# A change to a kernel

A Trainium2 kernel in raw Bass. Each change is traced through the code before it is run; then its result is given, and at the end why.

## The inputs

The reference program's inputs, by name, type and shape:

~~~text
x: float32 [8192, 128]
adj: float32 [8192, 8192]
L0_gnn_W: float32 [128, 128]
L0_ffn_gate_w: float32 [128, 8]
L0_ffn_gate_b: float32 [8]
L0_ffn_W1: float32 [8, 128, 256]
L0_ffn_b1: float32 [8, 256]
L0_ffn_W2: float32 [8, 256, 128]
L0_ffn_b2: float32 [8, 128]
L1_gnn_weight: float32 [256, 128]
L1_gnn_bias: float32 [128]
L1_ffn_Wg: float32 [128, 8]
L1_ffn_bg: float32 [8]
L1_ffn_W1: float32 [8, 128, 256]
L1_ffn_b1: float32 [8, 256]
L1_ffn_W2: float32 [8, 256, 128]
L1_ffn_b2: float32 [8, 128]
~~~

## The kernel

This version passes the check below. Parts that the changes do not touch are left out, as marked.

~~~python
from contextlib import ExitStack
import numpy as np
import concourse.bass as bass
from concourse import mybir
F32 = mybir.dt.float32
F32R = mybir.dt.float32r
ALU = mybir.AluOpType
ACT = mybir.ActivationFunctionType
AX = mybir.AxisListType
P = 128
N = 8192
D = 128
E = 8
H = 256
TOPK = 2
PW = 1024
NP = N // PW
JB = N // P
TT = PW // P
CH = 512
CT = CH // P
NC = PW // CH
RING = 4
WT = 2 * E * H // PW
UNITS = NC * E
LEAD = 3
LN_EPS = 1e-5
ROW_TILES = NP * TT * 8
def schedule(product, experts, last_of_layer=False, lead=0):
    at = {}
    def put(pos, what):
        at.setdefault(pos, []).append(what)
    if experts:
        put(-1, ("acc",))
        put(2, ("own",))
        put(4, ("graph_out",))
        put(12, ("turn",))
        put(15, ("gate",))
        put(21, ("weights_turn",))
        for u in range(UNITS):
            put(23 + 2 * u, ("unit", u))
        end = 55 if last_of_layer else 57
        put(55, ("drain", UNITS - 2))
        put(end, ("drain", UNITS - 1))
        put(55 if last_of_layer else 59, ("add", NC - 1))
    if last_of_layer:
        for p in range(NP - 1):
            for half in range(NC):
                put(8 * p + 4 * half - 1 - (0 if p + half == 0 else 3), ("next", p, half))
        for half in range(NC):
            put(55, ("next", NP - 1, half))
    tiles = range(JB) if product else ()
    for pos in range(-LEAD - 4, JB + LEAD):
        if product and 0 <= pos < JB:
            yield ("tile", pos)
        for what in at.get(pos - lead, ()) if pos < JB - 1 or not product else ():
            yield what
        if product and pos == JB - 1:
            for late in range(pos - lead, JB):
                yield from at.get(late, ())
            return
class Steps:
    def __init__(self, eng, sem):
        self.eng, self.sem, self.done, self.shift = eng, sem, 0, None
    def loop(self, var, first, per, times):
        self.shift, self.start, self.per, self.times = (var - first) * per, self.done, per, times
    def end_loop(self):
        assert self.done == self.start + self.per, (self.done - self.start, self.per)
        self.done, self.shift = self.start + self.per * self.times, None
    def wait(self, ins):
        ins.then_inc(self.sem, 1)
        self.done += 1
        self.eng.wait_ge(self.sem, self.done if self.shift is None else self.shift + self.done)
def two_layers(nc, x, adj_rows, adj_cols, w_gnn0, w_gnn1_own, w_gnn1_agg, bias_gnn1, w_experts,
               b1, b2, w_gate, b_gate, ident_in, select_in, below_in, out):
    ctx = ExitStack()
    with ctx:
        def sb(name, shape, dt=F32):
            return ctx.enter_context(nc.sbuf_tensor(name, shape, dt))
        def sem(name):
            return ctx.enter_context(nc.semaphore(name))
        xs = sb("xs", [P, JB, D])
        y_hi = sb("y_hi", [P, JB, D], F32R)
        y_lo = sb("y_lo", [P, JB, D], F32R)
        raw = sb("raw", [P, RING, PW])
        a_hi = sb("a_hi", [P, RING, PW], F32R)
        a_lo = sb("a_lo", [P, RING, PW], F32R)
# ... lines 88 to 95 left out
        turn = sb("turn", [P, CT, D])
# ... lines 97 to 103 left out
        gate = sb("gate", [P, 2 * E])
# ... lines 105 to 112 left out
        below = sb("below", [P, E * E])
        sums = sb("sums", [P, TT, 8])
        d_is = sb("d_is", [P, JB])
        deg = sb("deg", [P, TT])
        stats = sb("stats", [P, TT, 6])
        mv = sb("mv", [P, TT, 2])
        rstd = sb("rstd", [P, TT])
        rscale = sb("rscale", [P, TT])
        pad = sb("pad", [P, 1])
        minus_half = sb("minus_half", [P, TT])
        lg = sb("lg", [P, TT, E])
        pr = sb("pr", [P, TT, E])
        top = sb("top", [P, TT])
        inv = sb("inv", [P, TT])
        rank = sb("rank", [P, TT, E])
# ... lines 128 to 132 left out
        cmp_gt = act[:, 0, :].rearrange("p (t a b) -> p t a b", t=TT, a=E)
        cmp_eq = act[:, 1, :].rearrange("p (t a b) -> p t a b", t=TT, a=E)
        acc = ctx.enter_context(nc.psum_tensor("acc", [P, NC, CH], F32))
        hid = ctx.enter_context(nc.psum_tensor("hid", [P, 2, CH], F32))
        cwb = ctx.enter_context(nc.psum_tensor("cwb", [P, CH], F32))
        yps = ctx.enter_context(nc.psum_tensor("yps", [P, CH], F32))
        mix = ctx.enter_context(nc.psum_tensor("mix", [P, NC, CH], F32))
# ... lines 140 to 144 left out
        row_sum_act = sem("row_sum_act")
        row_sum_dve = sem("row_sum_dve")
        w_hi_made = sem("w_hi_made")
        w_lo_made = sem("w_lo_made")
        a_hi_made = sem("a_hi_made")
        a_lo_made = sem("a_lo_made")
        a_used = sem("a_used")
        y_made = sem("y_made")
        y_hi_made = sem("y_hi_made")
        y_lo_made = sem("y_lo_made")
        acc_saved = sem("acc_saved")
        xn_made = sem("xn_made")
        xt_psum = sem("xt_psum")
# ... lines 158 to 164 left out
        exp_made = sem("exp_made")
# ... lines 166 to 172 left out
        g_hi_made = sem("g_hi_made")
        g_lo_made = sem("g_lo_made")
        y_done = sem("y_done")
        y_saved = sem("y_saved")
        out_psum = sem("out_psum")
        out_added = sem("out_added")
        dve_step = sem("dve_step")
        half_set = sem("half_set")
        deg_made = sem("deg_made")
        deg_rooted = sem("deg_rooted")
        next_var = sem("next_var")
        next_rstd = sem("next_rstd")
        token_var = sem("token_var")
        token_rstd = sem("token_rstd")
# ... lines 187 to 191 left out
        def turns(G, layer, again):
            return G * NC if layer == 0 else NC * NP + (G - NP) * 2 * NC + again * NC
        def tile_use(G, jb):
            return ROW_TILES // RING + WT // RING + (G * JB + jb) // RING if isinstance(G, int) \
                else G * (JB // RING) + (ROW_TILES + WT + jb) // RING
        def panel(t, G, layer, n=TT, first=0):
            if isinstance(G, int):
                a = (G - layer * NP) * TT + first
                return t[:, a:a + n]
            return t[:, bass.ds((G - layer * NP) * TT + first, n)]
        block = ctx.enter_context(nc.Block())
        @block.sync
        def _(sp):
            sp.dma_start(xs[:], x).then_inc(x_in, 16)
            for t, src in consts:
                sp.dma_start(t[:], src).then_inc(consts_in, 16)
            def row_tiles(r, first):
                for c in range(8):
                    if not (first and c < RING):
                        sp.wait_ge(row_sum_dve if c % 2 else row_sum_act, r * 4 + (c - RING) // 2 + 1)
                    src = adj_rows[r, c] if isinstance(r, int) else \
                        adj_rows[bass.ds(r, 1), c].rearrange("o p n -> (o p) n")
                    sp.dma_start(raw[:, c % RING], src).then_inc(landed[c % RING], 16)
            row_tiles(0, True)
            with sp.Fori(1, JB) as r:
                row_tiles(r, False)
            def weight_tiles(layer):
                for i in range(WT):
                    if layer == 0:
                        sp.wait_ge(row_sum_dve if i % 2 else row_sum_act, (ROW_TILES - RING + i) // 2 + 1)
                    else:
                        sp.wait_ge(a_lo_made, (NP + 1) * JB - RING + i + 1)
                    sp.dma_start(raw[:, i], w_experts[layer, i]).then_inc(landed[i], 16)
            def col_tiles(G, layer, skip=0):
                for jb in range(JB):
                    if jb >= skip:
                        sp.wait_ge(a_lo_made, G * JB + jb - RING + 1)
                    src = adj_cols[G - layer * NP, jb] if isinstance(G, int) else \
                        adj_cols[bass.ds(G - layer * NP, 1), jb].rearrange("o p n -> (o p) n")
                    sp.dma_start(raw[:, jb % RING], src).then_inc(landed[jb % RING], 16)
            weight_tiles(0)
            sp.wait_ge(w_lo_made, WT)
            col_tiles(0, 0, skip=RING)
            with sp.Fori(1, NP) as G:
                col_tiles(G, 0)
            col_tiles(NP, 1)
            weight_tiles(1)
            sp.wait_ge(w_lo_made, 2 * WT)
            with sp.Fori(NP + 1, 2 * NP) as G:
                col_tiles(G, 1)
            for p in range(NP):
                for c in range(NC):
                    sp.wait_ge(out_added, (NP + p) * NC + c + 1)
                    a = p * TT + c * CT
                    sp.dma_start(out[:, a:a + CT], xs[:, a:a + CT]).then_inc(stored, 16)
            sp.wait_ge(stored, 16 * NP * NC)
        @block.tensor
        def _(pe):
            def three(o, l_hi, l_lo, r_hi, r_lo, start, stop):
                pe.matmul(o, l_hi, r_hi, start=start, stop=False)
                pe.matmul(o, l_hi, r_lo, start=False, stop=False)
                return pe.matmul(o, l_lo, r_hi, start=False, stop=stop)
            def tile(G, layer, jb, first_panel):
                if jb == 0 and not (isinstance(G, int) and G == 0):
                    pe.wait_ge(acc_saved, G)
                if first_panel and jb % CT == 0:
                    pe.wait_ge(y_lo_made, layer * NP * NC + jb // CT + 1)
                pe.wait_ge(a_lo_made, G * JB + jb + 1)
                s = jb % RING
                for hi_or_lo, left in ((a_hi, y_hi), (a_lo, y_hi), (a_hi, y_lo)):
                    for c in range(NC):
                        mm = pe.matmul(acc[:, c], left[:, jb], hi_or_lo[:, s, c * CH:(c + 1) * CH],
                                       start=(jb == 0 and hi_or_lo is a_hi and left is y_hi),
                                       stop=(jb == JB - 1 and left is y_lo))
                mm.then_inc(a_used, 1)
            def turn_chunks(G, layer, again):
                pe.wait_ge(xn_made, turns(G, layer, again) // NC + 1 if isinstance(G, int) else
                           (G + 1 if layer == 0 else (G - NP) * 2 + (NP + again + 1)))
                for c in range(NC):
                    for t in range(CT):
                        mm = pe.transpose(mix[:, c, t * P:(t + 1) * P], xn[:, c * CT + t], ident[:])
                    mm.then_inc(xt_psum, 1)
            def graph_out(G, layer):
                pe.wait_ge(acc_saved, G + 1)
                if layer == 1:
                    pe.wait_ge(xt_lo_made, turns(G, layer, 0) + NC)
                for c in range(NC):
                    for t in range(CT):
                        o = mix[:, c, t * P:(t + 1) * P]
                        col = slice(t * P, (t + 1) * P)
                        if layer == 1:
                            pe.matmul(o, xt_hi[:, c, col], wg1_own_hi[:], start=True, stop=False)
                            pe.matmul(o, xt_hi[:, c, col], wg1_own_lo[:], start=False, stop=False)
                            pe.matmul(o, xt_lo[:, c, col], wg1_own_hi[:], start=False, stop=False)
                        mm = pe.matmul(o, acc_s[:, c, col], (wg1_agg if layer else wg0)[:],
                                       start=(layer == 0), stop=True)
                    mm.then_inc(graph_psum, 1)
            def gates(G, layer):
                pe.wait_ge(xt_lo_made, turns(G, layer, layer) + NC)
                ge = slice(layer * E, (layer + 1) * E)
                for c in range(NC):
                    for t in range(CT):
                        col = slice(t * P, (t + 1) * P)
                        mm = three(mix[:, c, t * E:(t + 1) * E], xt_hi[:, c, col], xt_lo[:, c, col],
                                   gate_hi[:, ge], gate_lo[:, ge], True, True)
                mm.then_inc(gate_psum, 1)
            def weights_turn(G):
                pe.wait_ge(cw_made, G + 1)
                for c in range(NC):
                    for t in range(CT):
                        mm = pe.transpose(mix[0:2 * E, c, t * P:(t + 1) * P],
                                          cw_pair[:, c * CT + t].bitcast(F32), ident[:])
                    mm.then_inc(cwt_psum, 1)
# ... lines 305 to 320 left out
            def add(G, c):
                pe.wait_ge(y_saved, G * NC + c + 1)
                for t in range(CT):
                    mm = pe.transpose(mix[:, c, t * P:(t + 1) * P], turn[:, t], ident[:])
                mm.then_inc(out_psum, 1)
            def unit(G, layer, u):
                c, e = divmod(u, E)
                if u == 0:
                    pe.wait_ge(cwt_made, (G + 1) * NC)
                if u > 0:
                    pe.wait_ge(scaled, (G * UNITS + u) * 2)
                pe.matmul(cwb[:], select_r[:, e:e + 1].broadcast_to([2 * E, P]), cw_t[:, c],
                          start=True, stop=True).then_inc(cwb_psum, 1)
                for half in range(2):
                    if u > 0:
                        pe.wait_ge(gelu_made, (G * UNITS + u - 1) * 2 + half + 1)
                    col = e * H + half * P
                    three(hid[:, half], w_hi[:, col // PW, col % PW:col % PW + P],
                          w_lo[:, col // PW, col % PW:col % PW + P], xt_hi[:, c], xt_lo[:, c],
                          True, True).then_inc(hid_psum, 1)
                if u == 0 and layer == 1:
                    pass
                if u >= 2:
                    second(G, layer, u - 2)
                if u == E + 2:
                    add(G, 0)
            def run(G, product, experts, layer, e_layer, first_panel=False, last=False):
                for what, *n in schedule(product, experts, last):
                    if what == "tile":
                        tile(G, layer, n[0], first_panel)
                    elif what == "own" and e_layer == 1:
                        turn_chunks(G - 1, 1, 0)
                    elif what == "graph_out":
                        graph_out(G - 1, e_layer)
                    elif what == "turn":
                        turn_chunks(G - 1, e_layer, e_layer)
                    elif what == "gate":
                        gates(G - 1, e_layer)
                    elif what == "weights_turn":
                        weights_turn(G - 1)
                    elif what == "unit":
                        unit(G - 1, e_layer, n[0])
                    elif what == "drain":
                        second(G - 1, e_layer, n[0])
                    elif what == "add":
                        add(G - 1, n[0])
# ... lines 367 to 376 left out
        def _(sc):
            def copy(o, i):
                return nc.scalar.activation(o, i, ACT.Copy)
            sc.wait_ge(consts_in, 16 * len(consts))
            copy(select_r[:], select[:])
            for full, hi, _ in splits:
                ins = copy(hi[:], full[:])
            ins.then_inc(consts_hi, 1)
            def next_y(count, p, layer, half):
                sc.wait_ge(y_made, count + 1)
                copy(panel(y_hi, p, layer, CT, half * CT), turn[:]).then_inc(y_hi_made, 1)
            def rows_of(p, first):
                for t in range(TT):
                    for c in range(0, 8, 2):
                        if t == 0 and c == 0 and not first:
                            sc.wait_ge(deg_made, p)
                        s = c % RING
                        sc.wait_ge(landed[s], (p * (TT * 8 // RING) + (t * 8 + c) // RING + 1) * 16)
                        nc.scalar.activation(raw[:, s], raw[:, s], ACT.Copy,
                                             accum_out=sums[:, t, c:c + 1]).then_inc(row_sum_act, 1)
                for half in range(NC):
                    next_y(p * NC + half, p, 0, half)
# ... lines 399 to 401 left out
            def weights(layer):
                for i in range(WT):
                    n = ROW_TILES // RING if layer == 0 else tile_use(NP + 1, 0)
                    sc.wait_ge(landed[i], (n + 1) * 16)
                    copy(w_hi[:, i], raw[:, i]).then_inc(w_hi_made, 1)
            def tile(G, jb, shift):
                s = jb % RING
                sc.wait_ge(landed[s], (tile_use(G, jb) + 1 + shift) * 16)
                if not (isinstance(G, int) and G == 0 and jb < RING):
                    sc.wait_ge(a_used, G * JB + jb - RING + 1)
                copy(a_hi[:, s], raw[:, s]).then_inc(a_hi_made, 1)
            def turned(G, layer, again):
                for c in range(NC):
                    sc.wait_ge(xt_psum, turns(G, layer, again) + c + 1)
                    copy(xt_hi[:, c], mix[:, c]).then_inc(xt_hi_made, 1)
            def unit(G, layer, u):
                for half in range(2):
                    v = (G * UNITS + u) * 2 + half
                    sc.wait_ge(hid_psum, v + 1)
                    if u > 0:
                        sc.wait_ge(g_lo_made, v - 1)
                    nc.scalar.activation(act[:, half], hid[:, half], ACT.Gelu,
                                         bias=eb1[:, layer, (u % E) * 2 + half:(u % E) * 2 + half + 1]
                                         ).then_inc(gelu_made, 1)
                for half in range(2):
                    v = (G * UNITS + u) * 2 + half
                    sc.wait_ge(scaled, v + 1)
                    if u >= 2:
                        sc.wait_ge(y_done, G * UNITS + u - 1)
                    copy(g_hi[:, (2 * u + half) % 4], act[:, half]).then_inc(g_hi_made, 1)
            def save_y(G, c):
                sc.wait_ge(y_done, G * UNITS + (c + 1) * E)
                if c > 0:
                    sc.wait_ge(out_psum, G * NC + c)
                copy(turn[:].rearrange("p t d -> p (t d)"), yps[:]).then_inc(y_saved, 1)
            def run(G, product, experts, layer, e_layer, last=False, shift=0):
                for what, *n in schedule(product, experts, last, LEAD if product else 0):
                    if what == "tile":
                        tile(G, n[0], shift)
                    elif what == "acc":
                        sc.wait_ge(a_used, G * JB)
                        copy(acc_s, acc[:]).then_inc(acc_saved, 1)
                    elif what == "own" and e_layer == 1:
                        turned(G - 1, 1, 0)
                    elif what == "turn":
                        turned(G - 1, e_layer, e_layer)
                    elif what == "gate" and e_layer == 0:
                        sc.wait_ge(logits_made, G)
                        nc.scalar.activation(pr[:], lg[:], ACT.Exp).then_inc(exp_made, 1)
                    elif what == "weights_turn":
                        for c in range(NC):
                            sc.wait_ge(cwt_psum, (G - 1) * NC + c + 1)
                            copy(cw_t[:, c], mix[0:2 * E, c]).then_inc(cwt_made, 1)
                    elif what == "unit":
                        unit(G - 1, e_layer, n[0])
                        if n[0] == E + 1:
                            save_y(G - 1, 0)
                    elif what == "drain" and n[0] == UNITS - 1:
                        save_y(G - 1, 1)
                    elif what == "next":
                        next_y(NP * NC + n[0] * NC + n[1], n[0] + NP, 1, n[1])
            weights(0)
            run(0, True, False, 0, 0)
            with sc.Fori(1, NP) as G:
                run(G, True, True, 0, 0)
            run(NP, True, True, 1, 0, last=True)
# ... lines 468 to 472 left out
        def _(pool):
            def root(t, n, made, done, count):
                pool.wait_ge(made, count + 1)
                nc.gpsimd.tensor_tensor(t[:, 0:n], t[:, 0:n], minus_half[:, 0:n], ALU.pow).then_inc(done, 1)
            def rows_of(p):
                root(deg, TT, deg_made, deg_rooted, p)
                for half in range(NC):
                    root(rstd, CT, next_var, next_rstd, p * NC + half)
            def unit(G, u):
                for half in range(2):
                    v = (G * UNITS + u) * 2 + half
                    pool.wait_ge(g_hi_made, v + 1)
                    s = (2 * u + half) % 4
                    nc.gpsimd.tensor_tensor(g_lo[:, s], act[:, half], g_hi[:, s].bitcast(F32),
                                            ALU.subtract).then_inc(g_lo_made, 1)
            def run(G, last=False):
                for what, *n in schedule(True, True, last, LEAD):
                    if what == "graph_out":
                        root(rstd, TT, token_var, token_rstd, G - 1)
                    elif what == "unit":
                        unit(G - 1, n[0])
                    elif what == "next":
                        root(rstd, CT, next_var, next_rstd, NP * NC + n[0] * NC + n[1])
            nc.gpsimd.memset(minus_half[:], -0.5).then_inc(half_set, 1)
            pool.wait_ge(half_set, 1)
            with pool.Fori(0, NP) as p:
                rows_of(p)
            with pool.Fori(1, NP) as G:
                run(G)
            run(NP, last=True)
            with pool.Fori(NP + 1, 2 * NP + 1) as G:
                run(G)
        @block.vector
        def _(ve):
            v = nc.vector
            steps = Steps(ve, dve_step)
            ve.wait_ge(consts_hi, 1)
            for full, hi, lo in splits:
                ins = v.tensor_tensor(lo[:], full[:], hi[:].bitcast(F32), ALU.subtract)
            ins.then_inc(consts_lo, 1)
            ve.wait_ge(x_in, 16)
            def moments(p, layer, first, n, var_sem, rstd_sem, count):
                v.memset(pad[:], 0.0)
                for t in range(n):
                    ins = v.bn_stats(stats[:, t], panel(xs, p, layer, 1, first + t).rearrange("p o d -> p (o d)"))
                steps.wait(ins)
                v.memset(pad[:], 0.0)
                for t in range(n):
                    ins = v.bn_aggr(mv[:, t], stats[:, t])
                steps.wait(ins)
                v.tensor_scalar(rstd[:, 0:n], mv[:, 0:n, 1], LN_EPS, None, ALU.add).then_inc(var_sem, 1)
                ve.wait_ge(rstd_sem, count + 1)
            def next_y(count, p, layer, half, scale):
                moments(p, layer, half * CT, CT, next_var, next_rstd, count)
                r = rstd
                if scale:
                    steps.wait(v.tensor_tensor(rscale[:, 0:CT], rstd[:, 0:CT],
                                               (d_is[:, half * CT + p * TT:half * CT + p * TT + CT] if isinstance(p, int)
                                                else d_is[:, bass.ds(p * TT + half * CT, CT)]), ALU.mult))
                    r = rscale
                for t in range(CT):
                    ins = v.tensor_scalar(turn[:, t], panel(xs, p, layer, 1, half * CT + t).rearrange("p o d -> p (o d)"),
                                          mv[:, t, 0:1], r[:, t:t + 1], ALU.subtract, ALU.mult)
                ins.then_inc(y_made, 1)
                ve.wait_ge(y_hi_made, count + 1)
                v.tensor_tensor(panel(y_lo, p, layer, CT, half * CT), turn[:],
                                panel(y_hi, p, layer, CT, half * CT).bitcast(F32),
                                ALU.subtract).then_inc(y_lo_made, 1)
                ve.wait_ge(y_lo_made, count + 1)
            def rows_of(p):
                for t in range(TT):
                    for c in range(1, 8, 2):
                        s = c % RING
                        ve.wait_ge(landed[s], (p * (TT * 8 // RING) + (t * 8 + c) // RING + 1) * 16)
                        v.tensor_reduce(sums[:, t, c:c + 1], raw[:, s], AX.X, ALU.add).then_inc(row_sum_dve, 1)
                ve.wait_ge(row_sum_act, (p + 1) * TT * 4)
                ve.wait_ge(row_sum_dve, (p + 1) * TT * 4)
                v.tensor_reduce(deg[:], sums[:], AX.X, ALU.add).then_inc(deg_made, 1)
                ve.wait_ge(deg_rooted, p + 1)
                scale = d_is[:, p * TT:(p + 1) * TT] if isinstance(p, int) else d_is[:, bass.ds(p * TT, TT)]
                steps.wait(v.tensor_copy(scale, deg[:]))
                for half in range(NC):
                    next_y(p * NC + half, p, 0, half, True)
# ... lines 556 to 561 left out
            def weights(layer):
                for i in range(WT):
                    ve.wait_ge(w_hi_made, layer * WT + i + 1)
                    v.tensor_tensor(w_lo[:, i], raw[:, i], w_hi[:, i].bitcast(F32),
                                    ALU.subtract).then_inc(w_lo_made, 1)
            def tile(G, jb):
                s = jb % RING
                ve.wait_ge(a_hi_made, G * JB + jb + 1)
                v.tensor_tensor(a_lo[:, s], raw[:, s], a_hi[:, s].bitcast(F32),
                                ALU.subtract).then_inc(a_lo_made, 1)
            def turned(G, layer, again):
                for c in range(NC):
                    ve.wait_ge(xt_hi_made, turns(G, layer, again) + c + 1)
                    v.tensor_tensor(xt_lo[:, c], mix[:, c], xt_hi[:, c].bitcast(F32),
                                    ALU.subtract).then_inc(xt_lo_made, 1)
            def graph_out(G, layer):
                for c in range(NC):
                    ve.wait_ge(graph_psum, G * NC + c + 1)
                    if layer == 0:
                        for t in range(CT):
                            xt = panel(xs, G, 0, 1, c * CT + t).rearrange("p o d -> p (o d)")
                            col = c * CT + t
                            ds = d_is[:, bass.ds(G * TT + col, 1)] if not isinstance(G, int) else \
                                d_is[:, G * TT + col:G * TT + col + 1]
                            ins = v.scalar_tensor_tensor(xt, mix[:, c, t * P:(t + 1) * P], ds, xt,
                                                         ALU.mult, ALU.add)
                    else:
                        xt = panel(xs, G, 1, CT, c * CT).rearrange("p t d -> p (t d)")
                        m = mix[:, c]
                        for t in range(CT):
                            ins = v.tensor_tensor(mix[:, c, t * P:(t + 1) * P], mix[:, c, t * P:(t + 1) * P],
                                                  bias1[:], ALU.add)
                        steps.wait(ins)
                        ins = v.scalar_tensor_tensor(xt, m, 0.0, xt, ALU.max, ALU.add)
                    steps.wait(ins)
                moments(G, layer, 0, TT, token_var, token_rstd, G)
                for t in range(TT):
                    ins = v.tensor_scalar(xn[:, t], panel(xs, G, layer, 1, t).rearrange("p o d -> p (o d)"),
                                          mv[:, t, 0:1], rstd[:, t:t + 1], ALU.subtract, ALU.mult)
                ins.then_inc(xn_made, 1)
            def gates(G, layer):
                ve.wait_ge(gate_psum, G + 1)
                ge = slice(layer * E, (layer + 1) * E)
                bg = gate_b[:, ge].unsqueeze(1).broadcast_to([P, CT, E])
                for c in range(NC):
                    ins = v.tensor_tensor(lg[:, c * CT:(c + 1) * CT],
                                          mix[:, c, 0:CT * E].rearrange("p (t e) -> p t e", e=E), bg, ALU.add)
                steps.wait(ins)
                score = lg
                if layer == 0:
                    steps.wait(v.tensor_reduce(top[:], lg[:], AX.X, ALU.max))
                    v.tensor_tensor(lg[:], lg[:], top[:].unsqueeze(2).broadcast_to([P, TT, E]),
                                    ALU.subtract).then_inc(logits_made, 1)
                    ve.wait_ge(exp_made, G + 1)
                    steps.wait(v.tensor_reduce(top[:], pr[:], AX.X, ALU.add))
                    steps.wait(v.reciprocal(inv[:], top[:]))
                    steps.wait(v.tensor_tensor(pr[:], pr[:], inv[:].unsqueeze(2).broadcast_to([P, TT, E]),
                                               ALU.mult))
                    score = pr
                other = score[:].unsqueeze(2).broadcast_to([P, TT, E, E])
                own = score[:].unsqueeze(3).broadcast_to([P, TT, E, E])
                v.tensor_tensor(cmp_gt, other, own, ALU.is_gt)
                steps.wait(v.tensor_tensor(cmp_eq, other, own, ALU.is_equal))
                eq = act[:, 1, :].rearrange("p (t n) -> p t n", t=TT)
                steps.wait(v.tensor_tensor(eq, eq, below[:].unsqueeze(1).broadcast_to([P, TT, E * E]),
                                           ALU.mult))
                steps.wait(v.tensor_tensor(act[:, 0], act[:, 0], act[:, 1], ALU.add))
                steps.wait(v.tensor_reduce(rank[:], cmp_gt, AX.X, ALU.add))
                if layer == 0:
                    ins = v.scalar_tensor_tensor(cw[:], rank[:], TOPK - 0.5, pr[:], ALU.is_lt, ALU.mult)
                else:
                    ins = v.tensor_scalar(cw[:], rank[:], TOPK - 0.5, None, ALU.is_lt)
                steps.wait(ins)
                steps.wait(v.tensor_copy(cw_pair[:, :, 0:E], cw[:]))
                v.tensor_tensor(cw_pair[:, :, E:2 * E], cw[:], cw_pair[:, :, 0:E].bitcast(F32),
                                ALU.subtract).then_inc(cw_made, 1)
            def unit(G, u):
                for half in range(2):
                    n = (G * UNITS + u) * 2 + half
                    if half == 0:
                        ve.wait_ge(cwb_psum, G * UNITS + u + 1)
                    ve.wait_ge(gelu_made, n + 1)
                    v.tensor_tensor(act[:, half], act[:, half], cwb[:], ALU.mult).then_inc(scaled, 1)
            def add(G, layer, c):
                ve.wait_ge(out_psum, G * NC + c + 1)
                xt = panel(xs, G, layer, CT, c * CT).rearrange("p t d -> p (t d)")
                v.tensor_tensor(xt, xt, mix[:, c], ALU.add).then_inc(out_added, 1)
            def run(G, product, experts, layer, e_layer, last=False):
                for what, *n in schedule(product, experts, last, LEAD if product else 0):
                    if what == "tile":
                        tile(G, n[0])
                    elif what == "acc" and e_layer == 1:
                        v.tensor_tensor(xn[:], panel(y_hi, G - 1, 1).bitcast(F32),
                                        panel(y_lo, G - 1, 1).bitcast(F32), ALU.add).then_inc(xn_made, 1)
                    elif what == "own" and e_layer == 1:
                        turned(G - 1, 1, 0)
                    elif what == "graph_out":
                        graph_out(G - 1, e_layer)
                    elif what == "turn":
                        turned(G - 1, e_layer, e_layer)
                    elif what == "gate":
                        gates(G - 1, e_layer)
                    elif what == "unit":
                        unit(G - 1, n[0])
                        if n[0] == E + 2:
                            add(G - 1, e_layer, 0)
                    elif what == "add":
                        add(G - 1, e_layer, n[0])
                    elif what == "next":
                        if n == [0, 0]:
                            ve.wait_ge(a_used, NP * JB)
                        if n[0] == NP - 1 and n[1] == 0:
                            ve.wait_ge(out_added, NP * NC)
                        next_y(NP * NC + n[0] * NC + n[1], n[0] + NP, 1, n[1], False)
            weights(0)
            run(0, True, False, 0, 0)
            def loop(first, layer, per):
                with ve.Fori(first, first + NP - 1) as G:
                    steps.loop(G, first, per, NP - 1)
                    run(G, True, True, layer, layer)
                    steps.end_loop()
            loop(1, 0, STEPS[0])
            run(NP, True, True, 1, 0, last=True)
            weights(1)
            loop(NP + 1, 1, STEPS[1])
            run(2 * NP, False, True, 1, 1)
STEPS = (15, 13)
def program(nc, shapes):
    args = [nc.dram_tensor("in_" + name, shape, F32, kind="ExternalInput").ap() for name, shape in shapes]
    out = nc.dram_tensor("out", (P, JB, D), F32, kind="ExternalOutput").ap()
    two_layers(nc, *args, out)
def kernel(x, adj, L0_gnn_W, L0_ffn_gate_w, L0_ffn_gate_b, L0_ffn_W1, L0_ffn_b1, L0_ffn_W2, L0_ffn_b2,
           L1_gnn_weight, L1_gnn_bias, L1_ffn_Wg, L1_ffn_bg, L1_ffn_W1, L1_ffn_b1, L1_ffn_W2, L1_ffn_b2):
    import concourse.bacc as bacc
    from concourse.bass_utils import run_bass_kernel_spmd
    def lay(a):
        return np.ascontiguousarray(a)
# ... lines 699 to 732 left out
~~~

## The check

Each version is built for the chip and then run in the instruction-level simulator with its race detector on. The run must end, and the outputs must be finite and agree with the reference within bounds. A version can fail by a data race, a semaphore race, a deadlock, NaN or inf, wrong values, a read of memory that it has not written, or a refusal by the build. The simulator fills memory that was never written with NaN and refuses most reads of bytes that still belong to an earlier tile.

## Change 1, to the kernel above

~~~diff
--- before.py
+++ after.py
@@ -26,6 +26,13 @@
 LEAD = 3
 LN_EPS = 1e-5
 ROW_TILES = NP * TT * 8
+def by_gpsimd(jb):
+    return jb < 24 and jb % 3 == 1
+PT = sum(by_gpsimd(jb) for jb in range(JB))
+def low_parts(G, jb):
+    mine = by_gpsimd(jb)
+    before = sum(by_gpsimd(j) == mine for j in range(jb + 1))
+    return mine, G * (PT if mine else JB - PT) + before
 def schedule(product, experts, last_of_layer=False, lead=0):
     at = {}
     def put(pos, what):
@@ -34,21 +41,25 @@
         put(-1, ("acc",))
         put(2, ("own",))
         put(4, ("graph_out",))
+        put(6, ("moments",))
+        put(9, ("normalise",))
         put(12, ("turn",))
-        put(15, ("gate",))
-        put(21, ("weights_turn",))
+        put(14, ("gate",))
+        put(16, ("softmax",))
+        put(17, ("rank",))
+        put(20, ("choose",))
+        put(22, ("weights_turn",))
         for u in range(UNITS):
             put(23 + 2 * u, ("unit", u))
-        end = 55 if last_of_layer else 57
         put(55, ("drain", UNITS - 2))
-        put(end, ("drain", UNITS - 1))
+        put(55 if last_of_layer else 57, ("drain", UNITS - 1))
         put(55 if last_of_layer else 59, ("add", NC - 1))
     if last_of_layer:
-        for p in range(NP - 1):
-            for half in range(NC):
-                put(8 * p + 4 * half - 1 - (0 if p + half == 0 else 3), ("next", p, half))
-        for half in range(NC):
-            put(55, ("next", NP - 1, half))
+        for i in range(NP * NC):
+            need = CT * i - 1
+            at_end = i >= (NP - 1) * NC
+            for n, before in ((1, 6), (2, 4), (3, 3)):
+                put(55 if at_end else max(need - before, -1), (f"next{n}", *divmod(i, NC)))
     tiles = range(JB) if product else ()
     for pos in range(-LEAD - 4, JB + LEAD):
         if product and 0 <= pos < JB:
@@ -117,7 +128,9 @@
         stats = sb("stats", [P, TT, 6])
         mv = sb("mv", [P, TT, 2])
         rstd = sb("rstd", [P, TT])
-        rscale = sb("rscale", [P, TT])
+        n_stats = sb("n_stats", [P, CT, 6])
+        n_mv = sb("n_mv", [P, CT, 2])
+        n_rstd = sb("n_rstd", [P, CT])
         pad = sb("pad", [P, 1])
         minus_half = sb("minus_half", [P, TT])
         lg = sb("lg", [P, TT, E])
@@ -148,6 +161,7 @@
         w_lo_made = sem("w_lo_made")
         a_hi_made = sem("a_hi_made")
         a_lo_made = sem("a_lo_made")
+        a_lo_pool = sem("a_lo_pool")
         a_used = sem("a_used")
         y_made = sem("y_made")
         y_hi_made = sem("y_hi_made")
@@ -176,6 +190,9 @@
         y_saved = sem("y_saved")
         out_psum = sem("out_psum")
         out_added = sem("out_added")
+        compared = sem("compared")
+        rank_made = sem("rank_made")
+        pool_step = sem("pool_step")
         dve_step = sem("dve_step")
         half_set = sem("half_set")
         deg_made = sem("deg_made")
@@ -199,6 +216,9 @@
                 a = (G - layer * NP) * TT + first
                 return t[:, a:a + n]
             return t[:, bass.ds((G - layer * NP) * TT + first, n)]
+        def wait_low(eng, G, jb):
+            mine, count = low_parts(G, jb)
+            eng.wait_ge(a_lo_pool if mine else a_lo_made, count)
         block = ctx.enter_context(nc.Block())
         @block.sync
         def _(sp):
@@ -220,12 +240,12 @@
                     if layer == 0:
                         sp.wait_ge(row_sum_dve if i % 2 else row_sum_act, (ROW_TILES - RING + i) // 2 + 1)
                     else:
-                        sp.wait_ge(a_lo_made, (NP + 1) * JB - RING + i + 1)
+                        wait_low(sp, NP, JB - RING + i)
                     sp.dma_start(raw[:, i], w_experts[layer, i]).then_inc(landed[i], 16)
             def col_tiles(G, layer, skip=0):
                 for jb in range(JB):
                     if jb >= skip:
-                        sp.wait_ge(a_lo_made, G * JB + jb - RING + 1)
+                        wait_low(sp, *((G, jb - RING) if jb >= RING else (G - 1, jb + JB - RING)))
                     src = adj_cols[G - layer * NP, jb] if isinstance(G, int) else \
                         adj_cols[bass.ds(G - layer * NP, 1), jb].rearrange("o p n -> (o p) n")
                     sp.dma_start(raw[:, jb % RING], src).then_inc(landed[jb % RING], 16)
@@ -256,7 +276,7 @@
                     pe.wait_ge(acc_saved, G)
                 if first_panel and jb % CT == 0:
                     pe.wait_ge(y_lo_made, layer * NP * NC + jb // CT + 1)
-                pe.wait_ge(a_lo_made, G * JB + jb + 1)
+                wait_low(pe, G, jb)
                 s = jb % RING
                 for hi_or_lo, left in ((a_hi, y_hi), (a_lo, y_hi), (a_hi, y_lo)):
                     for c in range(NC):
@@ -384,6 +404,8 @@
             ins.then_inc(consts_hi, 1)
             def next_y(count, p, layer, half):
                 sc.wait_ge(y_made, count + 1)
+                if isinstance(p, int) and p == NP and half == 0:
+                    sc.wait_ge(a_used, NP * JB)
                 copy(panel(y_hi, p, layer, CT, half * CT), turn[:]).then_inc(y_hi_made, 1)
             def rows_of(p, first):
                 for t in range(TT):
@@ -458,7 +480,7 @@
                             save_y(G - 1, 0)
                     elif what == "drain" and n[0] == UNITS - 1:
                         save_y(G - 1, 1)
-                    elif what == "next":
+                    elif what == "next2":
                         next_y(NP * NC + n[0] * NC + n[1], n[0] + NP, 1, n[1])
             weights(0)
             run(0, True, False, 0, 0)
@@ -477,7 +499,19 @@
             def rows_of(p):
                 root(deg, TT, deg_made, deg_rooted, p)
                 for half in range(NC):
-                    root(rstd, CT, next_var, next_rstd, p * NC + half)
+                    root(n_rstd, CT, next_var, next_rstd, p * NC + half)
+            def tile(G, jb):
+                s = jb % RING
+                pool.wait_ge(a_hi_made, G * JB + jb + 1)
+                nc.gpsimd.tensor_tensor(a_lo[:, s], raw[:, s], a_hi[:, s].bitcast(F32),
+                                        ALU.subtract).then_inc(a_lo_pool, 1)
+            def rank_of(G):
+                pool.wait_ge(compared, G + 1)
+                eq = act[:, 1, :].rearrange("p (t n) -> p t n", t=TT)
+                nc.gpsimd.tensor_tensor(eq, eq, below[:].unsqueeze(1).broadcast_to([P, TT, E * E]),
+                                        ALU.mult).then_inc(pool_step, 1)
+                pool.wait_ge(pool_step, G + 1)
+                nc.gpsimd.tensor_tensor(act[:, 0], act[:, 0], act[:, 1], ALU.add).then_inc(rank_made, 1)
             def unit(G, u):
                 for half in range(2):
                     v = (G * UNITS + u) * 2 + half
@@ -485,23 +519,29 @@
                     s = (2 * u + half) % 4
                     nc.gpsimd.tensor_tensor(g_lo[:, s], act[:, half], g_hi[:, s].bitcast(F32),
                                             ALU.subtract).then_inc(g_lo_made, 1)
-            def run(G, last=False):
-                for what, *n in schedule(True, True, last, LEAD):
-                    if what == "graph_out":
+            def run(G, e_layer, last=False, product=True, experts=True):
+                for what, *n in schedule(product, experts, last, LEAD if product else 0):
+                    if what == "tile" and by_gpsimd(n[0]):
+                        tile(G, n[0])
+                    elif what == "moments":
                         root(rstd, TT, token_var, token_rstd, G - 1)
+                    elif what == "rank":
+                        rank_of(G - 1)
                     elif what == "unit":
                         unit(G - 1, n[0])
-                    elif what == "next":
-                        root(rstd, CT, next_var, next_rstd, NP * NC + n[0] * NC + n[1])
+                    elif what == "next1":
+                        root(n_rstd, CT, next_var, next_rstd, NP * NC + n[0] * NC + n[1])
             nc.gpsimd.memset(minus_half[:], -0.5).then_inc(half_set, 1)
             pool.wait_ge(half_set, 1)
             with pool.Fori(0, NP) as p:
                 rows_of(p)
+            run(0, 0, experts=False)
             with pool.Fori(1, NP) as G:
-                run(G)
-            run(NP, last=True)
-            with pool.Fori(NP + 1, 2 * NP + 1) as G:
-                run(G)
+                run(G, 0)
+            run(NP, 0, last=True)
+            with pool.Fori(NP + 1, 2 * NP) as G:
+                run(G, 1)
+            run(2 * NP, 1, product=False)
         @block.vector
         def _(ve):
             v = nc.vector
@@ -511,34 +551,38 @@
                 ins = v.tensor_tensor(lo[:], full[:], hi[:].bitcast(F32), ALU.subtract)
             ins.then_inc(consts_lo, 1)
             ve.wait_ge(x_in, 16)
-            def moments(p, layer, first, n, var_sem, rstd_sem, count):
+            def moments(p, layer, first, n, st, m, r, var_sem):
                 v.memset(pad[:], 0.0)
                 for t in range(n):
-                    ins = v.bn_stats(stats[:, t], panel(xs, p, layer, 1, first + t).rearrange("p o d -> p (o d)"))
+                    ins = v.bn_stats(st[:, t], panel(xs, p, layer, 1, first + t).rearrange("p o d -> p (o d)"))
                 steps.wait(ins)
                 v.memset(pad[:], 0.0)
                 for t in range(n):
-                    ins = v.bn_aggr(mv[:, t], stats[:, t])
+                    ins = v.bn_aggr(m[:, t], st[:, t])
                 steps.wait(ins)
-                v.tensor_scalar(rstd[:, 0:n], mv[:, 0:n, 1], LN_EPS, None, ALU.add).then_inc(var_sem, 1)
-                ve.wait_ge(rstd_sem, count + 1)
-            def next_y(count, p, layer, half, scale):
-                moments(p, layer, half * CT, CT, next_var, next_rstd, count)
-                r = rstd
+                v.tensor_scalar(r[:, 0:n], m[:, 0:n, 1], LN_EPS, None, ALU.add).then_inc(var_sem, 1)
+            def next1(p, layer, half):
+                moments(p, layer, half * CT, CT, n_stats, n_mv, n_rstd, next_var)
+            def next2(count, p, layer, half, scale):
+                ve.wait_ge(next_rstd, count + 1)
                 if scale:
-                    steps.wait(v.tensor_tensor(rscale[:, 0:CT], rstd[:, 0:CT],
+                    steps.wait(v.tensor_tensor(n_rstd[:], n_rstd[:],
                                                (d_is[:, half * CT + p * TT:half * CT + p * TT + CT] if isinstance(p, int)
                                                 else d_is[:, bass.ds(p * TT + half * CT, CT)]), ALU.mult))
-                    r = rscale
                 for t in range(CT):
                     ins = v.tensor_scalar(turn[:, t], panel(xs, p, layer, 1, half * CT + t).rearrange("p o d -> p (o d)"),
-                                          mv[:, t, 0:1], r[:, t:t + 1], ALU.subtract, ALU.mult)
+                                          n_mv[:, t, 0:1], n_rstd[:, t:t + 1], ALU.subtract, ALU.mult)
                 ins.then_inc(y_made, 1)
+            def next3(count, p, layer, half):
                 ve.wait_ge(y_hi_made, count + 1)
                 v.tensor_tensor(panel(y_lo, p, layer, CT, half * CT), turn[:],
                                 panel(y_hi, p, layer, CT, half * CT).bitcast(F32),
                                 ALU.subtract).then_inc(y_lo_made, 1)
                 ve.wait_ge(y_lo_made, count + 1)
+            def next_y(count, p, layer, half, scale):
+                next1(p, layer, half)
+                next2(count, p, layer, half, scale)
+                next3(count, p, layer, half)
             def rows_of(p):
                 for t in range(TT):
                     for c in range(1, 8, 2):
@@ -594,7 +638,8 @@
                         steps.wait(ins)
                         ins = v.scalar_tensor_tensor(xt, m, 0.0, xt, ALU.max, ALU.add)
                     steps.wait(ins)
-                moments(G, layer, 0, TT, token_var, token_rstd, G)
+            def normalise(G, layer):
+                ve.wait_ge(token_rstd, G + 1)
                 for t in range(TT):
                     ins = v.tensor_scalar(xn[:, t], panel(xs, G, layer, 1, t).rearrange("p o d -> p (o d)"),
                                           mv[:, t, 0:1], rstd[:, t:t + 1], ALU.subtract, ALU.mult)
@@ -607,25 +652,23 @@
                     ins = v.tensor_tensor(lg[:, c * CT:(c + 1) * CT],
                                           mix[:, c, 0:CT * E].rearrange("p (t e) -> p t e", e=E), bg, ALU.add)
                 steps.wait(ins)
-                score = lg
                 if layer == 0:
                     steps.wait(v.tensor_reduce(top[:], lg[:], AX.X, ALU.max))
                     v.tensor_tensor(lg[:], lg[:], top[:].unsqueeze(2).broadcast_to([P, TT, E]),
                                     ALU.subtract).then_inc(logits_made, 1)
-                    ve.wait_ge(exp_made, G + 1)
-                    steps.wait(v.tensor_reduce(top[:], pr[:], AX.X, ALU.add))
-                    steps.wait(v.reciprocal(inv[:], top[:]))
-                    steps.wait(v.tensor_tensor(pr[:], pr[:], inv[:].unsqueeze(2).broadcast_to([P, TT, E]),
-                                               ALU.mult))
-                    score = pr
+            def compare(score):
                 other = score[:].unsqueeze(2).broadcast_to([P, TT, E, E])
                 own = score[:].unsqueeze(3).broadcast_to([P, TT, E, E])
-                v.tensor_tensor(cmp_gt, other, own, ALU.is_gt)
-                steps.wait(v.tensor_tensor(cmp_eq, other, own, ALU.is_equal))
-                eq = act[:, 1, :].rearrange("p (t n) -> p t n", t=TT)
-                steps.wait(v.tensor_tensor(eq, eq, below[:].unsqueeze(1).broadcast_to([P, TT, E * E]),
+                steps.wait(v.tensor_tensor(cmp_gt, other, own, ALU.is_gt))
+                v.tensor_tensor(cmp_eq, other, own, ALU.is_equal).then_inc(compared, 1)
+            def softmax(G):
+                ve.wait_ge(exp_made, G + 1)
+                steps.wait(v.tensor_reduce(top[:], pr[:], AX.X, ALU.add))
+                steps.wait(v.reciprocal(inv[:], top[:]))
+                steps.wait(v.tensor_tensor(pr[:], pr[:], inv[:].unsqueeze(2).broadcast_to([P, TT, E]),
                                            ALU.mult))
-                steps.wait(v.tensor_tensor(act[:, 0], act[:, 0], act[:, 1], ALU.add))
+            def choose(G, layer):
+                ve.wait_ge(rank_made, G + 1)
                 steps.wait(v.tensor_reduce(rank[:], cmp_gt, AX.X, ALU.add))
                 if layer == 0:
                     ins = v.scalar_tensor_tensor(cw[:], rank[:], TOPK - 0.5, pr[:], ALU.is_lt, ALU.mult)
@@ -649,7 +692,8 @@
             def run(G, product, experts, layer, e_layer, last=False):
                 for what, *n in schedule(product, experts, last, LEAD if product else 0):
                     if what == "tile":
-                        tile(G, n[0])
+                        if not by_gpsimd(n[0]):
+                            tile(G, n[0])
                     elif what == "acc" and e_layer == 1:
                         v.tensor_tensor(xn[:], panel(y_hi, G - 1, 1).bitcast(F32),
                                         panel(y_lo, G - 1, 1).bitcast(F32), ALU.add).then_inc(xn_made, 1)
@@ -659,20 +703,32 @@
                         graph_out(G - 1, e_layer)
                     elif what == "turn":
                         turned(G - 1, e_layer, e_layer)
+                    elif what == "moments":
+                        moments(G - 1, e_layer, 0, TT, stats, mv, rstd, token_var)
+                    elif what == "normalise":
+                        normalise(G - 1, e_layer)
                     elif what == "gate":
                         gates(G - 1, e_layer)
+                    elif what == "softmax":
+                        if e_layer == 0:
+                            softmax(G - 1)
+                        compare(lg if e_layer else pr)
+                    elif what == "choose":
+                        choose(G - 1, e_layer)
                     elif what == "unit":
                         unit(G - 1, n[0])
                         if n[0] == E + 2:
                             add(G - 1, e_layer, 0)
                     elif what == "add":
                         add(G - 1, e_layer, n[0])
-                    elif what == "next":
-                        if n == [0, 0]:
-                            ve.wait_ge(a_used, NP * JB)
+                    elif what == "next1":
                         if n[0] == NP - 1 and n[1] == 0:
                             ve.wait_ge(out_added, NP * NC)
-                        next_y(NP * NC + n[0] * NC + n[1], n[0] + NP, 1, n[1], False)
+                        next1(n[0] + NP, 1, n[1])
+                    elif what == "next2":
+                        next2(NP * NC + n[0] * NC + n[1], n[0] + NP, 1, n[1], False)
+                    elif what == "next3":
+                        next3(NP * NC + n[0] * NC + n[1], n[0] + NP, 1, n[1])
             weights(0)
             run(0, True, False, 0, 0)
             def loop(first, layer, per):
@@ -685,7 +741,7 @@
             weights(1)
             loop(NP + 1, 1, STEPS[1])
             run(2 * NP, False, True, 1, 1)
-STEPS = (15, 13)
+STEPS = (13, 11)
 def program(nc, shapes):
     args = [nc.dram_tensor("in_" + name, shape, F32, kind="ExternalInput").ap() for name, shape in shapes]
     out = nc.dram_tensor("out", (P, JB, D), F32, kind="ExternalOutput").ap()
~~~

### Trace

1. Hunks in order.
- `by_gpsimd`, `PT`, `low_parts`: choose the engine and give the count for each a_lo tile.
- `schedule`: splits graph_out, gate and next into moments, normalise, softmax, rank, choose and next1/2/3. Gate moves to 14 and weights_turn to 22.
- Buffers: `rscale` out; `n_stats`, `n_mv`, `n_rstd` in.
- Semaphores: `a_lo_pool`, `compared`, `rank_made`, `pool_step`.
- SP and PE: waits go through `wait_low`.
- ACT: a new a_used wait in next_y; the copy sits at next2.
- Pool: tiles, rank_of, split runs, n_rstd roots.
- DVE: the functions are split and the DVE a_used wait goes. STEPS becomes (13, 11).

2. Counts. `by_gpsimd` holds for 1,4,7,10,13,16,19,22, so PT = 8 and DVE makes 56 per panel. Tile 0: DVE, G*56+1. Tile 1: pool, G*8+1. Tile 22: pool, G*8+8. Tile 63: DVE, G*56+56. Each engine makes its tiles in jb order, and `run(0, 0, experts=False)` supplies panel 0 on Pool. Pool makes panels 0, 1..7, 8 and 9..15, and run 16 has no product. These match DVE's panels.

3. Is raw overwritten under a Pool read? SP before tile 5 waits for tile 1's `a_lo_pool`. Before tile 0 of panel G it waits (G-1, 60), a DVE tile: (G-1)*56+53. `weight_tiles(1)` waits tiles 60..63 of NP. Slot s is always guarded by the tile that last used it. ACT's raw read precedes a_hi_made, which both low-part makers await. Closed.

4. Can a_lo or a_hi be overwritten under a reader? Tile 5 on DVE reuses slot 1 of Pool's tile 1. DVE awaits a_hi_made for 5, for which ACT awaited a_used covering tile 1, and PE had awaited a_lo_pool for tile 1. WAW, WAR and Pool's a_hi read are ordered across engines. Pool's operands are SBUF, and g_lo already uses the same F32R output form.

5. Does the ring deadlock? With LEAD 3, an item at k follows tile k+3 on ACT, DVE and Pool. ACT's tile k+3 needs PE tile k-1, before PE's item k. Hard points:
- Pool's moments at 6 follow position 9. DVE's graph_out at position 7 needs PE's at 4, and PE needs only Pool tiles 1 and 4.
- Rank on Pool follows tile 20 and awaits `compared`, from DVE at position 19.
- Choose on DVE follows tile 23, whose a_hi needs PE tile 19. Pool made tile 19 before rank.
- PE's weights_turn at 22 awaits cw_made from there, again needing only PE tile 19.
- Exp on ACT follows tile 17, awaiting DVE gates after tile 17, which need PE gates after 14.
No cycle.

6. The next chain. i=0: next1, next2, next3 at -1. i=1: next1 and next2 at -1, next3 at 0. i=2: 1, 3, 4. i=6: 17, 19, 20. i=12: 41, 43, 44. i=14 and 15: all at 55. PE tile 4i needs next3(i), at 4i-4 and so after DVE tile 4i-1, requiring PE tile 4i-5. i=0 follows tile 2, needing no PE tile of this panel. At 55, position 58 needs PE tile 54, while tile 56 is the one waiting. Pool follows the same list; at 17 rank precedes next1(6), and DVE's next2(6) at 19 follows compare at 16. No cycle.

7. `turn` is shared with save_y. save_y(0) is on ACT in unit 9 at 41. next3(11) on DVE is at 40, before DVE's unit 9, whose `scaled` ACT awaited before save_y. next2(12) at 43 looks dangerous: does it overwrite turn before PE transposes? Units are put into `at[43]` before next, so DVE runs unit 10 and `add`, with `ve.wait_ge(out_psum, ...)`, first. At 55, drain and add precede next1..3 likewise. No turn use falls between next2(12) at 43 and next3(12) at 44. Closed.

8. y_hi overwrite. DVE's removed a_used wait protected panel 0's y. ACT now waits `a_used, NP * JB` for p == NP, half 0, before its copy. DVE's y_lo write awaits y_hi_made, so it is ordered transitively. next2 itself writes only turn, covered by out_psum of the previous panel.

9. Statistics. moments(G-1) uses stats, mv and rstd across 6 to 9, and interleaved next1 uses the n_ set, so there is no clobber. rstd: DVE write, token_var, Pool root, token_rstd, normalise. n_rstd: next_var, root, `ve.wait_ge(next_rstd, count + 1)`; the in-place scale is followed by steps.wait. n_mv is step-waited after bn_aggr. next1(14) awaits out_added NP*NC for its xs panel. The Trainium skill's VectorE page warns that the drain does not make same-engine read-after-write safe; each newly split pair has a semaphore.

10. act and rank. compare step-waits cmp_gt, then increments `compared` on cmp_eq. Pool multiplies act[:,1] in place, waits pool_step G+1, adds into act[:,0] and increments rank_made. DVE's reduce awaits it. 8*64 = 512 fills one act half, and `below` broadcasts to [P,8,64]. Could a previous unit's Pool read of act still be open? DVE's add of that panel awaited out_psum, behind y_saved and y_done; second's waits are among the lines left out, but its operand is g_lo. ACT's gelu for unit 0 comes after cwt_made, so after choose and rank_made.

11. mix. Gates at 14 awaits all xt_lo_made, after DVE's turned reads. weights_turn awaits cw_made, after DVE read the gate logits. Turn awaits xn_made, after graph_out's reads. No two engines are unordered on a bank here.

12. pr and lg. Exp's pr is read after exp_made. The next Exp awaits logits_made, behind step-waited choose. Layer 1 compares lg after a step wait, and layer 0's lg is not overwritten before exp_made.

13. Step counts. Layer 0: graph_out 2, moments 2, gates 2, softmax 3, compare 1, choose 3 = 13. Layer 1: 4+2+1+1+3 = 11. Both match STEPS. A rows_of trip keeps 1 + 2*(2+1) = 7, so the left-out loop constant need not change.

14. Space: by the buffers' own sizes, 96+32+16 less 32 adds 112 bytes per partition. Several buffers are left out, so the total cannot be formed. One semaphore for each new name is added, out of the 256 on the core, of which some are reserved.

15. Weighing: no fault was found. The riskiest new access is next2(12)'s write of turn at 43, closed by DVE's earlier `ve.wait_ge(out_psum, ...)` in add; next is Pool's act update, closed by `compared` and `rank_made`. Residual doubt lies in the left-out lines and SBUF headroom. The forecast is a pass.

Verdict before the run: it passes the check (chance of passing: 84 in 100).

### Result

The version passed the check.

## Why change 1 passed

A near version failed with a data race:

~~~text
RaceCondition: Single-core race (core 0)
WRITE(turn) without proper synchronization with prior op READ(turn) which is PE instruction #5396, but this WRITE is only synchronized with PE instructions through #5368.
Prior Instruction I-3575 :  PE Matmult wait:S[y_saved]>=15 out=[dt.float32@mix_set:[[1024, 128], [1, 128]]] in=[dt.float32@ident_set:[[128, 128], [1, 128]], dt.float32@turn_set:[[512, 128], [1, 128]]] start_tensor_calc=True stop_tensor_calc=True is_transpose=True tile_size=(128, 128) tile_position=(0, 0) 
[cut]
~~~

From that version to this one:

~~~diff
--- before.py
+++ after.py
@@ -59,5 +59,5 @@
             need = CT * i - 1
             at_end = i >= (NP - 1) * NC
-            for n, before in ((1, 7), (2, 5), (3, 4)):
+            for n, before in ((1, 6), (2, 4), (3, 3)):
                 put(55 if at_end else max(need - before, -1), (f"next{n}", *divmod(i, NC)))
     tiles = range(JB) if product else ()
~~~

The weakest place is the shared buffer `turn` in the `last=True` run. There `save_y(G, 0)` fills it on ACT in unit 9, at 23+2*9 = 41. PE transposes it in `add(G, 0)` and DVE's `next2` overwrites it.

For i = 12, `need` is 4*12-1 = 47, so this version puts `next2` at 47-4 = 43. Unit 10 also sits at 43 and was `put` first. DVE therefore runs `add` with `ve.wait_ge(out_psum, G * NC + c + 1)` before it writes `turn`, and PE increments `out_psum` on the last of those transposes.

The near version had `(2, 5)`, which puts `next2` at 42, one position before that wait. Its message names a PE transpose reading `turn` with `wait:S[y_saved]>=15`. That is G*NC+c+1 = 7*2+0+1, so panel 7, chunk 0, in the last layer-0 run. The WRITE's own instruction is cut; it is likely `next2(12)`.

The deciding rule comes from the code and the message: an overwrite of `turn` must follow a wait that covers its last PE read. In the version before change 1, `next_y` for i = 12 stood at 8*6-1-3 = 44, after unit 10.

On a chip. No chip run of this version is shown, and a pass in the simulator leaves that open.

The trace in hindsight. The forecast was right. Step 7 decided it: `next2(12)` at 43 falls behind DVE's `out_psum` wait in unit 10, and this is the place where the near version raced. Recounted: 8 Pool and 56 DVE tiles per panel, 13 and 11 steps, 7 steps per `rows_of` trip, 112 bytes of growth in the buffers' own sizes. The pass settles the doubt over SBUF headroom in step 14. In step 10 the order behind `y_done` rested on the left-out `second`; the race detector raised nothing there, which settles it for the simulator only.

To carry over. When pieces of work are moved by position in a static schedule, list for each shared buffer the position of every write and of the wait that covers its last read. Where both share a position, check the order in which they were put there.
